# Pre-LayerNorm self-attention followed by a gated, token-shifted squared-ReLU feed-forward

A Trainium2 kernel in raw Bass, and a series of changes to it. Each change is traced through the code, then its result is given.

`attention_pass` handles one batch per `entry`: the tensor engine multiplies and transposes, the vector engine takes row maxima and normalises, and the scalar engine does the Exp, with 64 slots of scores, turned probabilities and products with `v` staggered against each other. `LAST_SLOT` adds slots that drain the pipeline, and in the late slots of a batch the engines prepare the LayerNorm and the first projections of the next one. Heads go through `oT` to `o_scratch` in DRAM, and `mix_pass` reads them back in 16 chunks of 512 rows for the output projection, residual, second LayerNorm and gated feed-forward. Most products use high and low parts of their operands to keep precision. Each engine runs its own program, and counted semaphores, mostly with thresholds linear in the batch, chunk or slot, order the hand-overs of SBUF buffers and PSUM banks within each pass.

## The inputs

The reference program's inputs, by name, type and shape:

~~~text
L0_attn_x: float32 [8, 1024, 512]
L0_attn_W_qk: float32 [512, 1024]
L0_attn_b_qk: float32 [1024]
L0_attn_W_v: float32 [512, 512]
L0_attn_b_v: float32 [512]
L0_attn_W_out: float32 [512, 512]
L0_attn_b_out: float32 [512]
L0_attn_ln_gamma: float32 [512]
L0_attn_ln_beta: float32 [512]
L0_ffn_W_r: float32 [512, 512]
L0_ffn_W_k: float32 [512, 512]
L0_ffn_W_v: float32 [512, 512]
L0_ffn_mu_r: float32 [512]
L0_ffn_mu_k: float32 [512]
~~~

## The kernel

This version passes the check below. Parts that the changes do not touch are left out, as marked.

~~~python
from contextlib import ExitStack
import concourse.bass as bass
from concourse import mybir
F32 = mybir.dt.float32
F32R = mybir.dt.float32r
ALU = mybir.AluOpType
ACT = mybir.ActivationFunctionType
AX_X = mybir.AxisListType.X
P = 128
B, T, C = 8, 1024, 512
HEADS, DH = 8, 64
KC = C // P
TT = T // P
HALF = T // 2
SLOTS = HEADS * TT
LAST_SLOT = SLOTS + 6
QUAD = 4
EPS = 1e-5
RSQRT2 = 2.0 ** -0.5
SCALE = DH ** -0.5
def f32(ap):
    return ap.bitcast(F32)
def query_tile(r):
    return r // 2 + (TT // 2) * (r % 2)
def attention_pass(nc, x, w_qk, b_qk, w_v, b_v, o_scratch, ln1_stats, ident):
    with ExitStack() as ctx:
        def sb(name, shape, dt=F32):
            return ctx.enter_context(nc.sbuf_tensor(name, shape, dt))
        def sem(name):
            return ctx.enter_context(nc.semaphore(name))
# ... lines 31 to 37 left out
        xT_lo = sb("xT_lo", [P, KC, T], F32R)
        q_hilo = [sb(f"q_hilo{i}", [P, T], F32R) for i in range(2)]
        k_hihi = [sb(f"k_hihi{i}", [P, T], F32R) for i in range(2)]
        k_lolo = [sb(f"k_lolo{i}", [P, T], F32R) for i in range(2)]
        v = sb("v", [P, TT, C])
        probs = [sb(f"probs{i}", [P, T]) for i in range(3)]
        probsT = sb("probsT", [P, 2, TT, 2, 2 * P])
        neg_max = sb("neg_max", [P, 2, TT])
        row_sum = sb("row_sum", [P, 2, TT])
        inv_wide = sb("inv_wide", [P, 2, TT, DH])
        inv_cols = sb("inv_cols", [P, HALF])
        oT = [sb(f"oT{i}", [P, HALF]) for i in range(2)]
        xb = sb("xb", [P, TT, C])
        xhat = [sb(f"xhat{i}", [P, C]) for i in range(2)]
        bn6 = sb("bn6", [P, TT, 6])
        mean_var = sb("mean_var", [P, TT, 2])
        rstd = sb("rstd", [P, TT])
        neg_half = sb("neg_half", [P, TT])
        eps = sb("eps", [P, TT])
        wqk_raw = probsT[:, 0].rearrange("p a b c -> p (a b c)").rearrange("p (k h d s) -> p k h d s", k=KC, h=HEADS, s=2)
        wv_raw = probsT[:, 1].rearrange("p a b c -> p (a b c)")[:, 0:KC * C].rearrange("p (k n) -> p k n", k=KC)
        ps_scores = [ctx.enter_context(nc.psum_tensor(f"ps_scores{i}", [P, T], F32)) for i in range(2)]
        ps_turnA = ctx.enter_context(nc.psum_tensor("ps_turnA", [P, 4, P], F32))
        ps_turnB = ctx.enter_context(nc.psum_tensor("ps_turnB", [P, 4, P], F32))
        ps_o = ctx.enter_context(nc.psum_tensor("ps_o", [P, HALF], F32))
        ps_misc = ctx.enter_context(nc.psum_tensor("ps_misc", [P, HALF], F32))
        misc4 = ps_misc[:, :].rearrange("p (k n) -> p k n", k=KC)
        w_in = sem("w_in")
# ... lines 66 to 68 left out
        bn_step = sem("bn_step")
        eps_done = sem("eps_done")
        rstd_done = sem("rstd_done")
        half_set = sem("half_set")
        xhat_done = sem("xhat_done")
        xhatT_done = sem("xhatT_done")
# ... lines 75 to 81 left out
        v_stored = sem("v_stored")
        scores_done = sem("scores_done")
        max_done = sem("max_done")
        exp_done = sem("exp_done")
        turnA_done = sem("turnA_done")
        turnB_done = sem("turnB_done")
        turnA_stored = sem("turnA_stored")
        turnB_stored = sem("turnB_stored")
        pv_done = sem("pv_done")
        inv_done = sem("inv_done")
        inv_turned = sem("inv_turned")
        inv_stored = sem("inv_stored")
        o_done = sem("o_done")
        oT_free = [sem(f"oT_free{i}") for i in range(2)]
        ident_set = sem("ident_set")
        stats_kept = sem("stats_kept")
        x_tiles = x.rearrange("b (t p) c -> b p t c", p=P)
        with nc.Block() as block:
            @block.sync
            def _(sp):
# ... lines 102 to 107 left out
                def load_x(b, i):
                    sp.dma_start(xb[:, 2 * i:2 * i + 2, :], x_tiles[b][:, 2 * i:2 * i + 2, :]).then_inc(x_in[i], 16)
                def copy_k(b, h):
                    sp.wait_ge(qk_lo_done, 16 * b + 2 * h + 2)
                    sp.dma_start(f32(k_hihi[h % 2][0:DH, :]), f32(k_hihi[h % 2][DH:P, :])).then_inc(k_copied[h % 2], 16)
                    sp.dma_start(f32(k_lolo[h % 2][0:DH, :]), f32(k_lolo[h % 2][DH:P, :])).then_inc(k_copied[h % 2], 16)
                def store_o(b, h):
                    sp.wait_ge(o_done, 8 * b + h + 1)
                    for half in range(2):
                        sp.dma_start(o_scratch[b][half, h, :, :],
                                     oT[h % 2][half * DH:(half + 1) * DH, :]).then_inc(oT_free[h % 2], 16)
# ... lines 119 to 121 left out
                def entry(b, last):
                    for h in range(HEADS + 1):
                        if h == 0 and not last:
                            sp.wait_ge(xhat_done, 8 * b + 8)
                        if h < 4 and not last:
                            load_x(b + 1, h)
                        if h < HEADS - 1:
                            copy_k(b, h + 1)
                        if h == HEADS and not last:
                            copy_k(b + 1, 0)
                        if h >= 1:
                            store_o(b, h - 1)
# ... lines 134 to 136 left out
                for i in range(2):
                    sp.wait_ge(oT_free[i], 16 + 128 * B)
            @block.gpsimd
            def _(pool):
                pool.memset(ident[:, :], 0.0).then_inc(ident_set, 1)
                pool.wait_ge(ident_set, 1)
                pool.affine_select(out=ident[:, :], in_=ident[:, :], compare_op=ALU.not_equal, fill=1.0, base=0,
                                   pattern=[[-1, P]], channel_multiplier=1).then_inc(ident_set, 1)
                pool.memset(neg_half[:, :], -0.5).then_inc(half_set, 1)
                pool.memset(eps[:, :], EPS).then_inc(half_set, 1)
                pool.wait_ge(half_set, 2)
                def rstd_of(b):
                    pool.wait_ge(bn_done, b + 1)
                    pool.tensor_tensor(rstd[:, :], mean_var[:, :, 1], eps[:, :], ALU.add).then_inc(eps_done, 1)
                    pool.wait_ge(eps_done, b + 1)
                    pool.tensor_tensor(rstd[:, :], rstd[:, :], neg_half[:, :], ALU.pow).then_inc(rstd_done, 1)
                rstd_of(0)
                with pool.Fori(0, B - 1) as b:
                    rstd_of(b + 1)
            @block.vector
            def _(dve):
                for i in range(2):
                    dve.memset(oT[i][:, :], 0.0).then_inc(oT_free[i], 16)
                dve.wait_ge(w_in, 80)
                steps = 0
                for kc in range(KC):
                    for s, scale in enumerate((SCALE, 1.0)):
                        raw = wqk_raw[:, kc, :, :, s]
                        dve.tensor_scalar(wqk_hi[:, kc, :, s, :], raw, scale, None, ALU.mult).then_inc(w_split, 1)
                        steps += 1
                        dve.wait_ge(w_split, steps)
                        dve.scalar_tensor_tensor(wqk_lo[:, kc, :, s, :], raw, scale, f32(wqk_hi[:, kc, :, s, :]),
                                                 ALU.mult, ALU.subtract).then_inc(w_split, 1)
                        steps += 1
                dve.tensor_copy(wv_hi[:, :, :], wv_raw).then_inc(w_split, 1)
                dve.tensor_scalar(bqk[0:DH, :], bqk[0:DH, :], SCALE, None, ALU.mult).then_inc(w_split, 1)
                dve.wait_ge(w_split, steps + 2)
                dve.tensor_tensor(wv_lo[:, :, :], wv_raw, f32(wv_hi[:, :, :]), ALU.subtract).then_inc(w_split, 1)
                def stats(b, t):
                    dve.wait_ge(x_in[t // 2], 16 * b + 16)
                    dve.bn_stats(bn6[:, t, :], xb[:, t, :]).then_inc(bn_step, 1)
                def aggregate():
                    for t in range(TT):
                        ins = dve.bn_aggr(mean_var[:, t, :], bn6[:, t, :])
                    ins.then_inc(bn_done, 1)
                def keep_stats(b):
                    dve.wait_ge(rstd_done, b + 1)
                    dve.tensor_copy(ln1_stats[:, bass.ds(b * TT, TT), 0], mean_var[:, :, 0])
                    dve.tensor_copy(ln1_stats[:, bass.ds(b * TT, TT), 1], rstd[:, :]).then_inc(stats_kept, 1)
                def normalise(b, t):
                    if t >= 2:
                        dve.wait_ge(xhatT_done, 8 * b + t - 1)
                    dve.tensor_scalar(xhat[t % 2][:, :], xb[:, t, :], mean_var[:, t, 0:1], rstd[:, t:t + 1],
                                      ALU.subtract, ALU.mult).then_inc(xhat_done, 1)
                def store_xT_lo(b, t):
                    dve.wait_ge(xT_hi_done, 8 * b + t + 1)
                    cols = slice(t * P, (t + 1) * P)
                    dve.tensor_tensor(xT_lo[:, :, cols], misc4, f32(xT_hi[:, :, cols]),
                                      ALU.subtract).then_inc(xT_lo_done, 1)
                def store_qk_lo(b, h, half):
# ... lines 197 to 201 left out
                    dve.scalar_tensor_tensor(k_lolo[i][DH:P, cols], ps_misc[DH:P, :], bqk[DH:P, h:h + 1],
                                             f32(k_hihi[i][DH:P, cols]), ALU.add, ALU.subtract).then_inc(qk_lo_done, 1)
                for t in range(TT):
                    stats(0, t)
# ... lines 206 to 215 left out
                def entry(b, last):
                    for t in range(TT):
                        dve.wait_ge(v_done, 8 * b + t + 1)
                        dve.tensor_tensor(v[:, t, :], ps_scores[t // 2 % 2][:, t % 2 * HALF:(t % 2 + 1) * HALF],
                                          bv[:, :], ALU.add).then_inc(v_stored, 1)
                    for n in range(LAST_SLOT + 1):
                        h, r = n // TT, n % TT
                        if r == 6 and h >= 1:
                            dve.wait_ge(pv_done, 8 * b + h)
                            dve.wait_ge(inv_stored, 8 * b + h)
                            dve.wait_ge(oT_free[(h - 1) % 2], 128 * b + 16 + 32 * ((h - 1) // 2))
                            dve.tensor_tensor(oT[(h - 1) % 2][:, :], ps_o[:, :], inv_cols[:, :],
                                              ALU.mult).then_inc(o_done, 1)
                        if n == 6 * TT and not last:
                            dve.wait_ge(bn_step, 8 * b + 16)
                        if n < SLOTS:
                            dve.wait_ge(scores_done, 64 * b + n + 1)
                            dve.tensor_reduce(neg_max[:, h % 2, r:r + 1], ps_scores[n % 2][:, :], AX_X, ALU.max,
                                              negate=True).then_inc(max_done, 1)
                        if r == 1 and h >= 1:
                            dve.wait_ge(exp_done, 64 * b + 8 * h)
                            dve.reciprocal(inv_wide[:, (h - 1) % 2, :, :],
                                           row_sum[:, (h - 1) % 2, :].unsqueeze(2).broadcast_to([P, TT, DH])).then_inc(inv_done, 1)
                        if r in (2, 5) and h < HEADS - 1:
                            store_qk_lo(b, h + 1, r // 3)
                        if r in (2, 5) and h == HEADS and not last:
                            store_qk_lo(b + 1, 0, r // 3)
                        if not last:
                            if h == 5:
                                stats(b + 1, r)
                            if h == 6 and r == 0:
                                aggregate()
                            if h == 6 and r == 5:
                                keep_stats(b + 1)
                            if h == 6 and r >= 6:
                                normalise(b + 1, r - 6)
                            if 57 <= n <= 64:
                                store_xT_lo(b + 1, n - 57)
                            if 57 <= n <= 62:
                                normalise(b + 1, n - 55)
                        if 2 <= n < SLOTS + 2:
                            m = n - 2
                            dve.wait_ge(turnB_done, 64 * b + m + 1)
                            dve.tensor_copy(probsT[:, m // QUAD % 2, 4:8, m % 2, m % QUAD // 2 * P:(m % QUAD // 2 + 1) * P],
                                            ps_turnB[:, :, :]).then_inc(turnB_stored, 1)
                with dve.Fori(0, B - 1) as b:
                    entry(b, False)
                entry(B - 1, True)
            @block.scalar
            def _(act):
                def store_xT_hi(b, t):
                    act.wait_ge(xhatT_done, 8 * b + t + 1)
                    act.activation(xT_hi[:, :, t * P:(t + 1) * P], misc4, ACT.Copy).then_inc(xT_hi_done, 1)
                def store_qk_hi(b, h, half):
                    act.wait_ge(qk_done, 16 * b + 2 * h + half + 1)
                    cols = slice(half * HALF, (half + 1) * HALF)
                    i = h % 2
                    act.activation(q_hilo[i][0:DH, cols], ps_misc[0:DH, :], ACT.Identity, bias=bqk[0:DH, h:h + 1])
                    act.activation(k_hihi[i][DH:P, cols], ps_misc[DH:P, :], ACT.Identity,
                                   bias=bqk[DH:P, h:h + 1]).then_inc(qk_hi_done, 1)
# ... lines 276 to 279 left out
                def entry(b, last):
                    for n in range(LAST_SLOT + 1):
                        h, r = n // TT, n % TT
                        if 1 <= n <= SLOTS:
                            m = n - 1
                            act.wait_ge(max_done, 64 * b + m + 1)
                            if m >= 3:
                                act.wait_ge(turnB_done, 64 * b + m - 2)
                            act.activation(probs[m % 3][:, :], ps_scores[m % 2][:, :], ACT.Exp,
                                           bias=neg_max[:, m // TT % 2, m % TT:m % TT + 1],
                                           accum_out=row_sum[:, m // TT % 2, m % TT:m % TT + 1]).then_inc(exp_done, 1)
                        if r in (2, 5) and h < HEADS - 1:
                            store_qk_hi(b, h + 1, r // 3)
                        if r in (2, 5) and h == HEADS and not last:
                            store_qk_hi(b + 1, 0, r // 3)
                        if r == 3 and h >= 1:
                            act.wait_ge(inv_turned, 8 * b + h)
                            if h >= 2:
                                act.wait_ge(o_done, 8 * b + h - 1)
                            act.activation(inv_cols[:, :], ps_misc[:, :], ACT.Copy).then_inc(inv_stored, 1)
                        if not last and 57 <= n <= 64:
                            store_xT_hi(b + 1, n - 57)
                        if 2 <= n < SLOTS + 2:
                            m = n - 2
                            act.wait_ge(turnA_done, 64 * b + m + 1)
                            act.activation(probsT[:, m // QUAD % 2, 0:4, m % 2, m % QUAD // 2 * P:(m % QUAD // 2 + 1) * P],
                                           ps_turnA[:, :, :], ACT.Copy).then_inc(turnA_stored, 1)
                with act.Fori(0, B - 1) as b:
                    entry(b, False)
                entry(B - 1, True)
            @block.tensor
            def _(pe):
                def turn_xhat(b, t):
                    pe.wait_ge(xhat_done, 8 * b + t + 1)
                    for k in range(KC):
                        ins = pe.transpose(misc4[:, k, :], xhat[t % 2][:, k * P:(k + 1) * P], ident[:, :])
                    ins.then_inc(xhatT_done, 1)
# ... lines 317 to 326 left out
                def misc_free_of_qk(b, h, half):
                    pe.wait_ge(qk_hi_done, 16 * b + 2 * h + half + 1)
                    pe.wait_ge(qk_lo_done, 16 * b + 2 * h + half + 1)
                def misc_free_of_xhat(b, t):
                    pe.wait_ge(xT_hi_done, 8 * b + t + 1)
                    pe.wait_ge(xT_lo_done, 8 * b + t + 1)
# ... lines 333 to 342 left out
                def scores(b, n):
# ... lines 344 to 347 left out
                    if n >= 2:
                        pe.wait_ge(exp_done, 64 * b + n - 1)
                    tile = slice(query_tile(r) * P, (query_tile(r) + 1) * P)
                    for half in range(2):
# ... lines 352 to 356 left out
                def turn_probs(b, m):
                    pe.wait_ge(exp_done, 64 * b + m + 1)
                    for ps, first, stored, done in ((ps_turnA, 0, turnA_stored, turnA_done),
                                                    (ps_turnB, 4, turnB_stored, turnB_done)):
# ... lines 361 to 365 left out
                def p_at_v(b, quad, part):
                    h, q2 = quad // 2, quad % 2
                    if part == 0:
                        pe.wait_ge(turnA_stored, 64 * b + QUAD * quad + QUAD)
                        pe.wait_ge(turnB_stored, 64 * b + QUAD * quad + QUAD)
                        if q2 == 0 and h >= 1:
                            pe.wait_ge(o_done, 8 * b + h)
# ... lines 373 to 379 left out
                def spread_inv(b, h):
                    pe.wait_ge(inv_done, 8 * b + h + 1)
                    for m in range(4):
                        cols = inv_wide[:, h % 2, 2 * m:2 * m + 2, :].rearrange("p r d -> p (r d)")
                        ins = pe.transpose(ps_misc[:, m * P:(m + 1) * P], cols, ident[:, :])
                    ins.then_inc(inv_turned, 1)
                def entry(b, last):
                    for t in range(TT):
                        if t >= 4:
                            pe.wait_ge(v_stored, 8 * b + t - 3)
                        out = ps_scores[t // 2 % 2][:, t % 2 * HALF:(t % 2 + 1) * HALF]
                        prods = [(xt, w, kc) for kc in range(KC) for xt, w in ((xT_lo, wv_hi), (xT_hi, wv_lo), (xT_hi, wv_hi))]
                        for i, (xt, w, kc) in enumerate(prods):
                            ins = pe.matmul(out, xt[:, kc, t * P:(t + 1) * P], w[:, kc, :], start=(i == 0), stop=(i == 11))
                        ins.then_inc(v_done, 1)
                    pe.wait_ge(v_stored, 8 * b + TT)
                    for n in range(LAST_SLOT):
                        h, r = n // TT, n % TT
                        if n < SLOTS:
                            scores(b, n)
                        if 2 <= n < SLOTS + 2:
                            turn_probs(b, n - 2)
                        if n >= 6:
                            p_at_v(b, (n - 6) // QUAD, (n - 6) % QUAD)
                        if r == 2 and h >= 1:
                            if h == HEADS - 1 and not last:
                                misc_free_of_xhat(b + 1, 1)
                            elif h < HEADS - 1:
                                misc_free_of_qk(b, h + 1, 0)
                            elif not last:
                                misc_free_of_qk(b + 1, 0, 0)
                            spread_inv(b, h - 1)
                        if h < HEADS - 1 or (h == HEADS and not last):
                            nb, nh = (b, h + 1) if h < HEADS - 1 else (b + 1, 0)
                            if r == 0:
                                if h < HEADS - 1:
                                    misc_free_of_qk(b, h, 1)
                                else:
                                    misc_free_of_xhat(b + 1, TT - 1)
                                project_qk(nb, nh, 0, (0,))
                            if r == 1:
                                project_qk(nb, nh, 0, (1,))
                            if r == 3:
                                misc_free_of_qk(nb, nh, 0)
                                if h >= 1:
                                    pe.wait_ge(inv_stored, 8 * b + h)
                                project_qk(nb, nh, 1, (0,))
                            if r == 4:
                                project_qk(nb, nh, 1, (1,))
                        if h == HEADS - 1 and not last:
                            if r == 0:
                                misc_free_of_qk(b, h, 1)
                            else:
                                misc_free_of_xhat(b + 1, r - 1)
                            if r == 2:
                                pe.wait_ge(inv_stored, 8 * b + h)
                            turn_xhat(b + 1, r)
# ... lines 437 to 439 left out
def mix_pass(nc, x, o_scratch, w_out, b_out, gamma, beta, w_r, w_k, w_v, mu_r, mu_k, out, ln1_stats, ident):
    with ExitStack() as ctx:
        def sb(name, shape, dt=F32):
            return ctx.enter_context(nc.sbuf_tensor(name, shape, dt))
        def sem(name):
            return ctx.enter_context(nc.semaphore(name))
        CHUNK = T // 2
        NT = CHUNK // P
        CHUNKS = B * 2
        NAMES = ("out", "r", "k", "v")
# ... lines 450 to 480 left out
        bank = [ctx.enter_context(nc.psum_tensor(f"bank{i}", [P, C], F32)) for i in range(8)]
# ... lines 482 to 503 left out
        x2_done = sem("x2_done")
        bn2_step = sem("bn2_step")
        bn_2 = sem("bn_2")
        rstd_2_done = sem("rstd_2_done")
        ln2_done = sem("ln2_done")
# ... lines 509 to 512 left out
        mixed_done = {n: sem(f"mixed_{n}") for n in "kr"}
        m_hi_done = {n: sem(f"m_hi_{n}") for n in "kr"}
        m_lo_done = {n: sem(f"m_lo_{n}") for n in "kr"}
        k_done = sem("k_done")
        relu_done = sem("relu_done")
        act_hi_done = sem("act_hi_done")
        sq_done = sem("sq_done")
        act_lo_done = sem("act_lo_done")
        r_done = sem("r_done")
        gate_done = sem("gate_done")
        kv_done = sem("kv_done")
        rkv_done = sem("rkv_done")
        sum_done = sem("sum_done")
        out_done = sem("out_done")
        o_view = o_scratch.rearrange("b c h d t -> (b c) (h d) t").rearrange("g (k p) t -> g p k t", p=P)
        x_view = x.rearrange("b (c t p) n -> (b c) p t n", c=2, p=P)
        out_view = out.rearrange("b (c t p) n -> (b c) p t n", c=2, p=P)
        def spread(vec):
            return vec.rearrange("(o n) -> o n", o=1).broadcast_to([P, C])
        def over_steps(eng, step):
            step(0, 0, True, False)
            with eng.Fori(0, CHUNKS // 2 - 1) as i:
                step(2 * i + 1, 1, True, True)
                step(2 * i + 2, 0, True, True)
            step(CHUNKS - 1, 1, True, True)
            step(CHUNKS, 0, False, True)
        with nc.Block() as block:
            @block.sync
            def _(sp):
# ... lines 542 to 548 left out
                def load(g):
                    sp.dma_start(o_raw[:, :, :], o_view[g]).then_inc(o_in, 16)
                    sp.dma_start(xc[:, :, :], x_view[g]).then_inc(x_in, 16)
                sp.wait_ge(wo_split, 2)
                load(0)
                def step(g, par, first, second):
                    if first and not (isinstance(g, int) and g == CHUNKS - 1):
                        sp.wait_ge(o_lo_done, g + 1)
                        sp.wait_ge(x2_done, 4 * g + 4)
                        load(g + 1)
                    if second:
                        for t in range(NT):
                            sp.wait_ge(sum_done, 4 * g - 3 + t)
                            sp.dma_start(out_view[g - 1][:, t, :], gate[:, t, :]).then_inc(out_done, 16)
                over_steps(sp, step)
                sp.wait_ge(out_done, 16 * NT * CHUNKS)
            @block.gpsimd
            def _(pool):
                pool.memset(eps[:, :], EPS).then_inc(eps_step, 1)
                pool.memset(neg_half[:, :], -0.5).then_inc(eps_step, 1)
                pool.wait_ge(eps_step, 2)
                pool.wait_ge(small_set, 2)
                def step(g, par, first, second):
                    if first:
                        pool.wait_ge(bn_y, g + 1)
                        pool.tensor_tensor(rstd_y[:, :], mv_y[:, :, 1], eps[:, :], ALU.add).then_inc(eps_step, 1)
                        pool.wait_ge(eps_step, 2 * g + 3)
                        pool.tensor_tensor(rstd_y[:, :], rstd_y[:, :], neg_half[:, :], ALU.pow).then_inc(rstd_y_done, 1)
                        for t in range(NT):
                            pool.wait_ge(res_act, 4 * g + t + 1)
                            pool.tensor_tensor(xc[:, t, :], xc[:, t, :], bet[:, :], ALU.add).then_inc(res_done, 1)
                        pool.wait_ge(bn_2, g + 1)
                        pool.tensor_tensor(rstd_2[:, :], mv_2[:, :, 1], eps[:, :], ALU.add).then_inc(eps_step, 1)
                        pool.wait_ge(eps_step, 2 * g + 4)
                        pool.tensor_tensor(rstd_2[:, :], rstd_2[:, :], neg_half[:, :], ALU.pow).then_inc(rstd_2_done, 1)
                    if second:
                        for t in range(NT):
                            pool.wait_ge(rkv_done, 4 * g - 3 + t)
                            pool.tensor_tensor(gate[:, t, :], gate[:, t, :], x2[1 - par][:, t, :],
                                               ALU.add).then_inc(sum_done, 1)
                over_steps(pool, step)
            @block.vector
            def _(dve):
                dve.wait_ge(w_in[4], 80)
                dve.tensor_scalar(gam[:, :], gam[:, :], RSQRT2, None, ALU.mult).then_inc(small_set, 1)
                dve.tensor_scalar(bet[:, :], bet[:, :], RSQRT2, None, ALU.mult).then_inc(small_set, 1)
                for n in "kr":
                    dve.tensor_scalar(mu1[n][:, :], mu[n][:, :], -1.0, 1.0, ALU.mult, ALU.add).then_inc(small_set, 1)
                dve.memset(lnT[:, :, 0:1], 0.0).then_inc(small_set, 1)
                dve.wait_ge(w_in[0], 16)
# ... lines 599 to 608 left out
                def residual_scales(g):
                    dve.tensor_scalar(xs[:, :, 0], ln1_stats[:, bass.ds(g * NT, NT), 1], RSQRT2, None,
                                      ALU.mult).then_inc(xs_step, 1)
                    dve.tensor_copy(st1[:, :, 0], ln1_stats[:, bass.ds(g * NT, NT), 0]).then_inc(xs_step, 1)
                    dve.wait_ge(xs_step, 3 * g + 2)
                    dve.scalar_tensor_tensor(xs[:, :, 1], st1[:, :, 0], -1.0, xs[:, :, 0], ALU.mult,
                                             ALU.mult).then_inc(xs_step, 1)
                    dve.wait_ge(xs_step, 3 * g + 3)
                    dve.tensor_scalar(xs[:, :, 0], xs[:, :, 0], 1.0, None, ALU.add).then_inc(xs_done, 1)
                def split_o(g):
                    dve.wait_ge(o_hi_done, g + 1)
                    dve.tensor_tensor(o_lo[:, :, :], o_raw[:, :, :], f32(o_hi[:, :, :]), ALU.subtract).then_inc(o_lo_done, 1)
                def store_y(g, t):
                    dve.wait_ge(y_done, 4 * g + t + 1)
                    dve.tensor_tensor(y[:, t, :], ps_y[t % 2][:, :], bo[:, :], ALU.add).then_inc(y_stored, 1)
                    dve.wait_ge(y_stored, 4 * g + t + 1)
                    dve.bn_stats(bn6[:, t, :], y[:, t, :]).then_inc(bn_step, 1)
                def aggregate(mv, done):
                    for t in range(NT):
                        ins = dve.bn_aggr(mv[:, t, :], bn6[:, t, :])
                    ins.then_inc(done, 1)
                def residual(g, par, t):
                    dve.scalar_tensor_tensor(y[:, t, :], y[:, t, :], mv_y[:, t, 0:1], gam[:, :], ALU.subtract,
                                             ALU.mult).then_inc(t1_done, 1)
                    dve.wait_ge(res_done, 4 * g + t + 1)
                    dve.wait_ge(t1_done, 4 * g + t + 1)
                    dve.scalar_tensor_tensor(x2[par][:, t, :], y[:, t, :], rstd_y[:, t:t + 1], xc[:, t, :], ALU.mult,
                                             ALU.add).then_inc(x2_done, 1)
                    dve.wait_ge(x2_done, 4 * g + t + 1)
                    dve.bn_stats(bn6[:, t, :], x2[par][:, t, :]).then_inc(bn2_step, 1)
                def activation_lo(f, d):
                    dve.wait_ge(act_hi_done, 4 * f + d + 1)
                    dve.tensor_tensor(relu[:, d % 2, :], relu[:, d % 2, :], relu[:, d % 2, :], ALU.mult).then_inc(sq_done, 1)
                    dve.wait_ge(sq_done, 4 * f + d + 1)
                    dve.tensor_tensor(act_lo[:, d, :], relu[:, d % 2, :], f32(act_hi[:, d, :]),
                                      ALU.subtract).then_inc(act_lo_done, 1)
                def gated(f, t):
                    dve.wait_ge(kv_done, 4 * f + t + 1)
                    dve.wait_ge(gate_done, 4 * f + t + 1)
                    dve.tensor_tensor(gate[:, t, :], ps_v[t % 2][:, :], gate[:, t, :], ALU.mult).then_inc(rkv_done, 1)
                def mix(g, n):
                    for kc in range(KC):
                        dve.wait_ge(before_done[n], 4 * g + kc + 1)
                        dve.scalar_tensor_tensor(mixed[:, kc, :], lnT[:, kc, 1:CHUNK + 1], mu[n][:, kc:kc + 1],
                                                 mixed[:, kc, :], ALU.mult, ALU.add).then_inc(mixed_done[n], 1)
                    for kc in range(KC):
                        dve.wait_ge(m_hi_done[n], 4 * g + kc + 1)
                        dve.tensor_tensor(m_lo[n][:, kc, :], mixed[:, kc, :], f32(m_hi[n][:, kc, :]),
                                          ALU.subtract).then_inc(m_lo_done[n], 1)
                residual_scales(0)
                split_o(0)
                def step(g, par, first, second):
                    f = g - 1
                    if first:
                        for t in range(NT):
                            store_y(g, t)
                        dve.wait_ge(bn_step, 4 * g + 4)
                    if second:
                        activation_lo(f, 0)
                    if first:
                        aggregate(mv_y, bn_y)
                    if second:
                        activation_lo(f, 1)
                    if first:
                        dve.wait_ge(rstd_y_done, g + 1)
                    for t in range(NT):
                        if first:
                            residual(g, par, t)
                        if first and t == 3:
                            dve.wait_ge(bn2_step, 4 * g + 4)
                        if second and t >= 2:
                            activation_lo(f, t)
                        if first and t == 3:
                            aggregate(mv_2, bn_2)
                    if first and not (isinstance(g, int) and g == CHUNKS - 1):
                        residual_scales(g + 1)
                        split_o(g + 1)
                    if first:
                        if par == 1:
                            dve.tensor_copy(lnT[:, :, 0:1], lnT[:, :, CHUNK:CHUNK + 1]).then_inc(prev_done, 1)
                        else:
                            dve.memset(lnT[:, :, 0:1], 0.0).then_inc(prev_done, 1)
                        dve.wait_ge(rstd_2_done, g + 1)
                        for t in range(NT):
                            dve.tensor_scalar(y[:, t, :], x2[par][:, t, :], mv_2[:, t, 0:1], rstd_2[:, t:t + 1],
                                              ALU.subtract, ALU.mult).then_inc(ln2_done, 1)
                    if second:
                        for t in range(NT):
                            gated(f, t)
                    if first:
                        mix(g, "k")
                        mix(g, "r")
                over_steps(dve, step)
            @block.scalar
            def _(act):
                for i, n in enumerate(("r", "k", "v")):
                    for kc in range(KC):
                        u = KC * i + kc
                        act.wait_ge(w_turned, u + 1)
                        act.activation(hi[n][:, kc, :], bank[u % 8][:, :], ACT.Copy).then_inc(w_hi_done, 1)
                def split_o(g):
                    act.wait_ge(o_in, 16 * g + 16)
                    act.activation(o_hi[:, :, :], o_raw[:, :, :], ACT.Copy).then_inc(o_hi_done, 1)
                def mix_before(g, n, kc):
                    act.activation(mixed[:, kc, :], lnT[:, kc, 0:CHUNK], ACT.Copy,
                                   scale=mu1[n][:, kc:kc + 1]).then_inc(before_done[n], 1)
                def mix_hi(g, n, kc):
                    act.wait_ge(mixed_done[n], 4 * g + kc + 1)
                    act.activation(m_hi[n][:, kc, :], mixed[:, kc, :], ACT.Copy).then_inc(m_hi_done[n], 1)
                act.wait_ge(wo_split, 2)
                split_o(0)
                def step(g, par, first, second):
                    f = g - 1
                    if first:
                        act.wait_ge(x_in, 16 * g + 16)
                        act.wait_ge(xs_done, g + 1)
                        for t in range(NT):
                            act.activation(xc[:, t, :], xc[:, t, :], ACT.Identity, scale=xs[:, t, 0:1],
                                           bias=xs[:, t, 1:2]).then_inc(res_act, 1)
                    if second:
                        for d in range(KC):
                            act.wait_ge(k_done, 4 * f + d + 1)
                            if d >= 2:
                                act.wait_ge(act_lo_done, 4 * f + d - 1)
                            act.activation(relu[:, d % 2, :], ps_k[d % 2][:, :], ACT.Relu).then_inc(relu_done, 1)
                            act.wait_ge(relu_done, 4 * f + d + 1)
                            act.activation(act_hi[:, d, :], relu[:, d % 2, :], ACT.Square).then_inc(act_hi_done, 1)
                        for t in range(NT):
                            act.wait_ge(r_done, 4 * f + t + 1)
                            if not (isinstance(g, int) and g == 1):
                                act.wait_ge(out_done, 64 * f)
                            act.activation(gate[:, t, :], ps_r[t % 2][:, :], ACT.Sigmoid).then_inc(gate_done, 1)
                    if first and not (isinstance(g, int) and g == CHUNKS - 1):
                        split_o(g + 1)
                    if first:
                        for t in range(NT):
                            act.wait_ge(ln2_turned, 4 * g + t + 1)
                            if t == 0:
                                act.wait_ge(prev_done, g + 1)
                            act.activation(lnT[:, :, 1 + t * P:1 + (t + 1) * P],
                                           ps_y[t % 2][:, :].rearrange("p (k n) -> p k n", k=KC),
                                           ACT.Copy).then_inc(lnT_done, 1)
                        act.wait_ge(lnT_done, 4 * g + 4)
                        for kc in range(KC):
# ... lines 753 to 762 left out
            def _(pe):
# ... lines 764 to 774 left out
                def product(out, a_hi, a_lo, b_hi, b_lo, a_cols, b_cols, done):
                    prods = [(a, b, kc) for kc in range(KC) for a, b in ((a_lo, b_hi), (a_hi, b_lo), (a_hi, b_hi))]
                    for i, (a, b, kc) in enumerate(prods):
                        ins = pe.matmul(out, a[:, kc, a_cols], b[:, kc, b_cols], start=(i == 0), stop=(i == len(prods) - 1))
                    ins.then_inc(done, 1)
                whole = slice(0, C)
                def step(g, par, first, second):
                    f = g - 1
                    if first:
                        pe.wait_ge(o_hi_done, g + 1)
                        pe.wait_ge(o_lo_done, g + 1)
                        for t in range(NT):
                            if t < 2 and second:
                                pe.wait_ge(lnT_done, 4 * g - 1 + t)
                            if t >= 2:
                                pe.wait_ge(y_stored, 4 * g + t - 1)
                            product(ps_y[t % 2][:, :], o_hi, o_lo, hi["out"], lo["out"], slice(t * P, (t + 1) * P), whole, y_done)
                    if second:
                        pe.wait_ge(m_hi_done["k"], 4 * f + 4)
                        pe.wait_ge(m_lo_done["k"], 4 * f + 4)
                        for d in range(KC):
                            if d >= 2:
                                pe.wait_ge(relu_done, 4 * f + d - 1)
                            product(ps_k[d % 2][:, :], hi["k"], lo["k"], m_hi["k"], m_lo["k"], slice(d * P, (d + 1) * P), whole, k_done)
                        pe.wait_ge(m_hi_done["r"], 4 * f + 4)
                        pe.wait_ge(m_lo_done["r"], 4 * f + 4)
                        for t in range(NT):
                            if t >= 2:
                                pe.wait_ge(gate_done, 4 * f + t - 1)
                            product(ps_r[t % 2][:, :], m_hi["r"], m_lo["r"], hi["r"], lo["r"], slice(t * P, (t + 1) * P), whole, r_done)
                        pe.wait_ge(act_lo_done, 4 * f + 4)
                        for t in range(NT):
                            if t >= 2:
                                pe.wait_ge(rkv_done, 4 * f + t - 1)
                            product(ps_v[t % 2][:, :], act_hi, act_lo, hi["v"], lo["v"], slice(t * P, (t + 1) * P), whole, kv_done)
                    if first:
                        for t in range(NT):
                            pe.wait_ge(ln2_done, 4 * g + t + 1)
# ... lines 813 to 820 left out
def seq_preln_block(nc, x, w_qk, b_qk, w_v, b_v, w_out, b_out, gamma, beta, w_r, w_k, w_v2, mu_r, mu_k, out):
    with ExitStack() as ctx:
        ident = ctx.enter_context(nc.sbuf_tensor("ident", [P, P], F32))
        ln1_stats = ctx.enter_context(nc.sbuf_tensor("ln1_stats", [P, B * TT, 2], F32))
        o_scratch = nc.dram_tensor("o_scratch", [B, 2, HEADS, DH, HALF], F32, kind="Internal").ap()
        attention_pass(nc, x, w_qk, b_qk, w_v, b_v, o_scratch, ln1_stats, ident)
        mix_pass(nc, x, o_scratch, w_out, b_out, gamma, beta, w_r, w_k, w_v2, mu_r, mu_k, out, ln1_stats, ident)
_INS = ["L0_attn_x", "L0_attn_W_qk", "L0_attn_b_qk", "L0_attn_W_v", "L0_attn_b_v", "L0_attn_W_out", "L0_attn_b_out",
        "L0_attn_ln_gamma", "L0_attn_ln_beta", "L0_ffn_W_r", "L0_ffn_W_k", "L0_ffn_W_v", "L0_ffn_mu_r", "L0_ffn_mu_k"]
def kernel(**inputs):
# ... lines 831 to 836 left out
    for name in _INS:
        a = _np.ascontiguousarray(inputs[name])
        arrays[f"in_{name}_dram"] = a
        args.append(nc.dram_tensor(f"in_{name}_dram", a.shape, _mybir.dt.from_np(a.dtype), kind="ExternalInput").ap())
    args.append(nc.dram_tensor("out_dram", [B, T, C], F32, kind="ExternalOutput").ap())
# ... lines 842 to 845 left out
~~~

## The check

Each version is built for the chip and then run in the instruction-level simulator with its race detector on. The run must end, and the outputs must be finite and agree with the reference within bounds. A version can fail by a data race (a PSUM bank conflict among them), a semaphore race, a deadlock, NaN or inf, wrong values, a read of memory that it has not written, or a refusal by the build. The simulator fills memory that was never written with NaN and refuses most reads of bytes that still belong to an earlier tile.

## Change 1, to the kernel above

~~~diff
--- before.py
+++ after.py
@@ -53,7 +53,6 @@
         mean_var = sb("mean_var", [P, TT, 2])
         rstd = sb("rstd", [P, TT])
         neg_half = sb("neg_half", [P, TT])
-        eps = sb("eps", [P, TT])
         wqk_raw = probsT[:, 0].rearrange("p a b c -> p (a b c)").rearrange("p (k h d s) -> p k h d s", k=KC, h=HEADS, s=2)
         wv_raw = probsT[:, 1].rearrange("p a b c -> p (a b c)")[:, 0:KC * C].rearrange("p (k n) -> p k n", k=KC)
         ps_scores = [ctx.enter_context(nc.psum_tensor(f"ps_scores{i}", [P, T], F32)) for i in range(2)]
@@ -143,11 +142,10 @@
                 pool.affine_select(out=ident[:, :], in_=ident[:, :], compare_op=ALU.not_equal, fill=1.0, base=0,
                                    pattern=[[-1, P]], channel_multiplier=1).then_inc(ident_set, 1)
                 pool.memset(neg_half[:, :], -0.5).then_inc(half_set, 1)
-                pool.memset(eps[:, :], EPS).then_inc(half_set, 1)
-                pool.wait_ge(half_set, 2)
+                pool.wait_ge(half_set, 1)
                 def rstd_of(b):
                     pool.wait_ge(bn_done, b + 1)
-                    pool.tensor_tensor(rstd[:, :], mean_var[:, :, 1], eps[:, :], ALU.add).then_inc(eps_done, 1)
+                    pool.tensor_scalar(rstd[:, :], mean_var[:, :, 1], EPS, None, ALU.add).then_inc(eps_done, 1)
                     pool.wait_ge(eps_done, b + 1)
                     pool.tensor_tensor(rstd[:, :], rstd[:, :], neg_half[:, :], ALU.pow).then_inc(rstd_done, 1)
                 rstd_of(0)
~~~

The `eps` tile of `attention_pass` and its memset are removed, `rstd_of` adds `EPS` as an immediate through `tensor_scalar`, and the wait on `half_set` drops to 1. Two things are to be checked: whether every wait on `half_set` matches the increments that remain, and whether the `tensor_scalar` leaves variance plus `EPS` in `rstd`, ordered by `eps_done` before the `pow`.

`pool.memset(neg_half[:, :], -0.5).then_inc(half_set, 1)` supplies one increment, and `pool.wait_ge(half_set, 1)` asks for one. The wait stands before `rstd_of(0)`, so all 8 columns of `neg_half` hold -0.5 before the first `ALU.pow` reads them. The `eps` that `mix_pass` fills is a name of that function, counted on `eps_step`, and does not rest on the removed tile.

In `rstd_of` the input `mean_var[:, :, 1]` is a [128, 8] SBUF view. Its eight `bn_aggr` writes end in one `bn_done` increment, and the pool waits for `b + 1`. The `tensor_scalar` applies `ALU.add` with `EPS` and has `None` as second scalar, so each element becomes variance plus 1e-5, the value the tile held everywhere.

Each call adds one to `eps_done`, and calls 0 to 7 wait for 1 to 8. The Trainium skill's GPSIMD Engine Reference says that consecutive Pool instructions are no barrier and that a wait on the producer's semaphore is. That wait orders the `rstd` write before the in-place `pow`.

Verdict: it passes the check.

Result: the version passed the check.

## Change 2, to the kernel above

~~~diff
--- before.py
+++ after.py
@@ -253,11 +253,6 @@
                                 store_xT_lo(b + 1, n - 57)
                             if 57 <= n <= 62:
                                 normalise(b + 1, n - 55)
-                        if 2 <= n < SLOTS + 2:
-                            m = n - 2
-                            dve.wait_ge(turnB_done, 64 * b + m + 1)
-                            dve.tensor_copy(probsT[:, m // QUAD % 2, 4:8, m % 2, m % QUAD // 2 * P:(m % QUAD // 2 + 1) * P],
-                                            ps_turnB[:, :, :]).then_inc(turnB_stored, 1)
                 with dve.Fori(0, B - 1) as b:
                     entry(b, False)
                 entry(B - 1, True)
~~~

The vector engine's per-slot copy of `ps_turnB` into `probsT`, with its wait on `turnB_done` and its increment of `turnB_stored`, is taken out of `entry`. Two things are to be checked: whether every wait on `turnB_stored`, as in `p_at_v`, has increments that reach its count, and whether blocks 4 to 7 of `probsT` hold the current transposed probabilities when `p_at_v` reads them.

`p_at_v` executes `pe.wait_ge(turnB_stored, 64 * b + QUAD * quad + QUAD)` when `part == 0`. In batch 0 the thresholds run from 4 to 64, one count per slot, which is what the removed branch gave over the 64 slots of `2 <= n < SLOTS + 2`. `turn_probs` also carries `turnB_stored` as `stored` beside `ps_turnB`: there is one such tile, so from m = 1, in slot 3, the turn has to wait for the copy of m - 1. With the branch gone the semaphore stays at 0, so the tensor engine parks there, and it could in no case get past `p_at_v(0, 0, 0)` in slot 6, which needs 4.

The circle closes from there. `scores` has run for no slot beyond 3, so `scores_done` cannot exceed 4, and the vector engine needs 5 at n = 4. `turn_probs` has gone no further than the `ps_turnA` half of m = 1, so `turnA_done` cannot exceed 2, and the scalar engine's copy in slot 4 needs 3. Neither parked engine has an instruction left that feeds `turnB_stored`.

Blocks 4 to 7 of `probsT[:, 0]` overlie the second half of `wqk_raw`, so they hold raw weights. That second fault stays hidden, because the wait stands ahead of the read. The engines stay parked.

Verdict: it deadlocks.

Result: the version deadlocked.

~~~text
DeadlockException: Deadlock detected!
simulate(): machine quiescent with 17 timeline(s) still parked — deadlock:
  The program has branches, so an instruction said to be still to come may never run.
  Core 0: PE is stuck at I-2475 (Matmult, kernel.py:359): turnB_stored (Sem128) is 0 and must be >= 1. Nothing found on this core adds to it.
  Core 0: ACT is stuck at I-1246 (Activation, kernel.py:300): turnA_done (Sem125) is 2 and must be >= 3. PE I-2456 (Matmult, kernel.py:359) adds 1 on each pass of its loo
~~~

## Change 3, to the kernel above

~~~diff
--- before.py
+++ after.py
@@ -288,6 +288,11 @@
                             act.activation(probs[m % 3][:, :], ps_scores[m % 2][:, :], ACT.Exp,
                                            bias=neg_max[:, m // TT % 2, m % TT:m % TT + 1],
                                            accum_out=row_sum[:, m // TT % 2, m % TT:m % TT + 1]).then_inc(exp_done, 1)
+                        if 2 <= n < SLOTS + 2:
+                            m = n - 2
+                            act.wait_ge(turnA_done, 64 * b + m + 1)
+                            act.activation(probsT[:, m // QUAD % 2, 0:4, m % 2, m % QUAD // 2 * P:(m % QUAD // 2 + 1) * P],
+                                           ps_turnA[:, :, :], ACT.Copy).then_inc(turnA_stored, 1)
                         if r in (2, 5) and h < HEADS - 1:
                             store_qk_hi(b, h + 1, r // 3)
                         if r in (2, 5) and h == HEADS and not last:
~~~

A copy of `ps_turnA` into `probsT`, with its `turnA_done` wait and `turnA_stored` increment, is added after the Exp in the scalar engine's `entry`, and the existing copy later in the slot stays. Two things are to be checked: whether `turnA_stored` counts match the thresholds its waiters use, and whether each read of `ps_turnA` is ordered before `turn_probs` overwrites it.

Every slot from 2 to 65 holds two copies of the same m = n - 2, each adding one to `turnA_stored`: 128 per batch. The threshold in `p_at_v`, `64 * b + QUAD * quad + QUAD`, counts one per m. Quad 0 needs 4, reached with m = 1 in slot 3, while m = 2 and 3 are copied in slots 4 and 5. This fault can act from slot 6.

In batch 0 `turn_probs(b, 1)` waits for `exp_done` of 2, an Exp issued in slot 2 ahead of both copies. The new copy alone brings `turnA_stored` to 1, which says nothing about the second read of `ps_turnA`.

Slot 2 of batch 0 already breaks on `probsT`. The scalar engine issues the new copy into `probsT[:, 0, 0:4, 0, 0:P]`, then `store_qk_hi(b, 1, 0)`, then the existing copy into the same slice. Both copies wait for `turnA_done` of 1, which covers scalar work only through slot 1's Exp. The Trainium skill's ScalarE: Activation LUTs page states that back-to-back ACTIVATEs overlap, so issue order alone does not order the two writes, and no wait between them covers the first copy. Even where both write equal values, the race detector refuses the pair.

Verdict: it fails with a data race.

Result: the version failed with a data race.

~~~text
RaceCondition: Single-core race (core 0)
WRITE(probsT) without proper synchronization with prior op WRITE(probsT) which is Activation instruction #15, but this WRITE is only synchronized with Activation instructions through #13.
Prior Instruction I-1482 : ACT Activation wait:S[turnA_done]>=R[Activation_tmp_1473] out=[dt.float32@probsT_set:[[8192, 128], [512, 4], [1, 128]]] in=[dt.float32@ps_turnA_set:[[512, 128], [1, 512]], 0, 1, 0] func=ActivationFunctionType.Copy  update:S[turnA_stored]++1
Current Instruction I-1491 : ACT Activation wait:S[turnA_done]>=R[Activation_tmp_1473] out=[dt.float32@probsT_set:[[8192, 128], [512, 4], [1, 128]]] in=[dt.float32@ps_turnA_set:[[512, 128], [1, 512]], 0, 1, 0] func=ActivationFunctionType.Copy  update:S[turnA_stored]++1
Prior Instruction Traceback:
  File
~~~
